# A change to a kernel

A Trainium2 kernel in raw Bass. Each change is traced through the code before it is run; then its result is given, and at the end why.

## The inputs

From the reference program:

~~~python
kernel_name = 'mk_adaln_d1_jaxref_r4_cf4cc1'
~~~

The reference program's inputs, by name, type and shape:

~~~text
L0_attn_x: float32 [4, 2048, 256]
L0_attn_Wq: float32 [256, 256]
L0_attn_Wk: float32 [256, 256]
L0_attn_Wv: float32 [256, 256]
L0_attn_Wo: float32 [256, 256]
L0_ffn_norm_gamma: float32 [256]
L0_ffn_slot_norm_gamma: float32 [256]
L0_ffn_slot_embeds: float32 [8, 128, 256]
L0_ffn_w1: float32 [8, 256, 1024]
L0_ffn_b1: float32 [8, 1024]
L0_ffn_w2: float32 [8, 1024, 256]
L0_ffn_b2: float32 [8, 256]
L0_c: float32 [4, 256]
L0_wmod: float32 [256, 1536]
~~~

## The kernel

This version passes the check below. Parts that the changes do not touch are left out, as marked.

~~~python
import concourse.bass as bass
from concourse import mybir
from contextlib import ExitStack
import numpy as np
B, T, D = 4, 2048, 256
H, HD = 16, 16
P = 128
NT = T // P
NC = 4
CH = T // NC
KD = D // P
E, S, HID = 8, 128, 1024
M = E * S
JH = HID // P
PARTS = 3
Q_PART = [0, 0, 1, 1, 0, 2]
K_PART = [0, 1, 0, 1, 2, 0]
SLOTS = len(Q_PART)
KROWS = SLOTS * HD
BROWS = KROWS + PARTS
MU = 36
NMX = 3
NST = 3
LN_EPS = 1e-5
NEG = -1e30
LOWEST = -3e38
SCALE = HD ** -0.5
CHUNK_OF_QUAD = [0, 1, 1, 2, 2, 2, 3, 3, 3, 3]
FIRST_QUAD = [0, 1, 3, 6]
LAST_QUAD = [0, 2, 5, 9]
SQ = len(CHUNK_OF_QUAD)
UNITS_OF_QUAD = [3 if q in LAST_QUAD else 4 for q in range(SQ)]
FIRST_UNIT = [sum(UNITS_OF_QUAD[:q]) for q in range(SQ)]
SU = sum(UNITS_OF_QUAD)
WEIGH_AFTER = {FIRST_UNIT[q] + 1: q - 1 for q in range(1, SQ)}
EVAC_AFTER = {5: 0, 12: 1, 23: 2}
TURN_AFTER = {2: 3, 8: 0, 15: 1, 26: 2}
ROWS_AFTER = 34
MAXES_AHEAD = 3
MAXES_BY = [min(MU, MAXES_AHEAD + (8 * (u + 1)) // 7) for u in range(SU)]
NEGMAX_AFTER = MAXES_BY.index(MU)
DVE_LINKS_B = 73
def max_units():
    for c in range(NC):
        yield c, "diag", 0, 0
        yield c, "odd", 0, 0
        yield c, "even", 0, 0
        for kc in range(c):
            for r in range(4):
                yield c, "full", r, kc
FIRST_MAX_OF_LATER_HALF = [c for c, *_ in max_units()].index(NC // 2)
def adaln_block(nc, x, Wq, Wk, Wv, Wo, norm_gamma, slot_gamma, slot_embeds, w1, b1, w2, b2, cond, wmod,
                rope_cos, rope_sin, ident_in, mask_in, maskT_in, out):
    f32, bf16 = mybir.dt.float32, mybir.dt.bfloat16
    ALU, ACT, AX = mybir.AluOpType, mybir.ActivationFunctionType, mybir.AxisListType
    assert B & (B - 1) == 0
    x1_park = nc.dram_tensor("x1_park", (B, P, NT * D), f32, kind="Internal").ap()
    nc.disable_value_cache = True
    ctx = ExitStack()
    with ctx:
        def sb(name, shape, dt=f32):
            return ctx.enter_context(nc.sbuf_tensor(name, shape, dt))
        def sem(name):
            return ctx.enter_context(nc.semaphore(name))
        snT = sb("snT", [P, KD, M])
        wqkT = sb("wqkT", [P, KD, 4, P])
        wvT = sb("wvT", [P, KD, D])
        woT = sb("woT", [P, KD, D])
        wogT = sb("wogT", [P, KD, D])
        wmod_sb = sb("wmod_sb", [P, KD, 6 * D])
        modb = sb("modb", [P, 6 * D])
        modcol = sb("modcol", [P, 4])
        ident = sb("ident", [P, P])
        identb = sb("identb", [P, P], bf16)
        maskTb = sb("maskTb", [P, P], bf16)
        maskb = sb("maskb", [P, 4, P], bf16)
        zerosb = sb("zerosb", [P, P], bf16)
        ones = sb("ones", [P, P])
# ... lines 79 to 87 left out
        rnorm = sb("rnorm", [P, NT])
        pm = sb("pm", [P, NT, 5])
        negm = sb("negm", [P, NT])
        negr = sb("negr", [P, NT])
# ... lines 92 to 99 left out
        rcd = sb("rcd", [P, 2])
        diag = sb("diag", [P, 4, P])
        R1 = sb("R1", [P, 16384])
        R2 = sb("R2", [P, 16896])
        R3 = sb("R3", [P, 4112])
        R4 = sb("R4", [P, 4096])
        def view(r, a, n, dt=f32):
            v = r[:, a:a + n]
            return v if dt == f32 else v.bitcast(dt)
        QS = view(R1, 0, 6144, bf16).rearrange("p (s f t) -> p s f t", s=PARTS, f=2)
        KS = view(R1, 6144, 6144, bf16).rearrange("p (s f t) -> p s f t", s=PARTS, f=2)
# ... lines 111 to 114 left out
        vh = [view(R2, 7168 + 512 * i, 512).rearrange("p (t c) -> p t c", c=32) for i in range(3)]
        vall = view(R2, 8704, 4096).rearrange("p (t d) -> p t d", d=D)
        cosT = [view(R2, a, 512) for a in (16384, 12800, 13312, 13824)]
        sinT = [view(R2, 14336 + CH * c, 512) for c in range(NC)]
        xres = view(R2, 12800, 4096).rearrange("p (t d) -> p t d", d=D)
        rope_ab = [view(R2, 4096 * i, 2048).rearrange("p (n t) -> p n t", t=CH) for i in range(2)]
        rope_r = [view(R2, 2048 + 4096 * i, 1024).rearrange("p (f t) -> p f t", f=2) for i in range(2)]
        rope_r2 = [view(R2, 3072 + 4096 * i, 1024).rearrange("p (f t) -> p f t", f=2) for i in range(2)]
        hT = view(R3, 0, 4096).rearrange("p (k t) -> p k t", k=KD)
        xh = view(R1, 12288, 4096).rearrange("p (t d) -> p t d", d=D)
        otok = view(R4, 0, 4096).rearrange("p (t d) -> p t d", d=D)
        OT = hT
        osum = view(R3, 0, NT * (HD + 1)).rearrange("p (t i) -> p t i", i=HD + 1)
        xn = otok
        xnT = hT
        L = view(R1, 0, 16384).rearrange("p (n m) -> p n m", m=M)
        EcT = view(R2, 0, 16384).rearrange("p (e t) -> p e t", e=E)
        unused = view(R2, 16384, 512, bf16)
        negcb = view(R3, 0, 2048)
        negMb = view(R3, 2048, 1024)
        rdb = view(R3, 3072, 1024)
        slotsT = view(R3, 0, 2048).rearrange("p (k m) -> p k m", k=KD)
        eo = view(R3, 2048, E * (D + 1)).rearrange("p (e d) -> p e d", e=E)
        gate_next, gate_sign, gate_mag = (view(R3, D * i, D) for i in range(3))
        NR = 3
        w1s = [view(R1, 4096 * i, 2048).rearrange("p (k h) -> p k h", k=KD) for i in range(NR)]
        w2s = [view(R1, 4096 * i + 2048, 2048).rearrange("p (j d) -> p j d", j=JH) for i in range(NR)]
        b2b = view(R1, 12288, 2048).rearrange("p (e d) -> p e d", e=E)
        hTe = [view(R1, 14336 + 1024 * i, 1024).rearrange("p (j s) -> p j s", j=JH) for i in range(2)]
        x1 = otok
        ps = ctx.enter_context(nc.psum_tensor("ps", [P, 8, 512], f32))
        s_w = sem("weights_loaded")
        s_const = sem("constants_made")
        s_pt = sem("prologue_pe_done")
        s_pe_ = sem("prologue_evacuated")
        s_x = [sem(f"x_loaded{c}") for c in range(NC)]
        s_cs = [sem(f"rope_tables_loaded{c}") for c in range(NC)]
        s_silu = sem("silu_of_batch_ready")
        s_modp = sem("modulation_in_psum")
        s_mod = sem("modulation_ready")
        s_xh = sem("xhat_ready")
        s_tp = sem("transposed_in_psum")
        s_te = sem("transposed_evacuated")
        s_qk = sem("qk_in_psum")
        s_rab = sem("rope_products_ready")
        s_rr = sem("roped_ready")
        s_p0 = sem("first_part_ready")
        s_r2 = sem("first_rest_ready")
        s_p1 = sem("second_part_ready")
        s_p2 = sem("third_part_ready_q")
        s_p2k = sem("third_part_ready_k")
        s_ldf = sem("first_stack_half_loaded")
        s_v = sem("v_in_psum")
        s_vf = sem("v_evacuated")
        s_kone = sem("head_buffers_preset")
        s_ld = [sem(f"stack_loaded{i}") for i in range(3)]
        s_bias = [sem(f"max_rows_loaded{i}") for i in range(3)]
        s_mx = sem("max_block_in_psum")
        s_mxf = sem("max_block_reduced")
        s_nm = sem("negmax_parts_ready")
        s_nt = sem("negmax_transposed")
# ... lines 176 to 231 left out
        def each_head(eng, body):
            body(0, 0, 0)
            with eng.Fori(0, 4) as t:
                for r in (1, 2, 3):
                    body(t * 3 + r, t + r // 3, r % 3)
            for g in (13, 14, 15):
                body(g, g // 3, g % 3)
        s_passed = {id(e): sem(f"passed_{n}") for n, e in enumerate((nc.tensor, nc.vector, nc.gpsimd, nc.sync))}
        def plain(eng):
            eng.sem_inc(s_passed[id(eng)], 1)
        USES = [6, 5, 5]
# ... lines 243 to 247 left out
        pc = view(R1, 4480, 256)
        pmask = view(R1, 4736, 512)
        psq = view(R1, 5248, 256)
        pmaskT = view(R1, 5504, 128)
        @block.sync
        def _(sp):
# ... lines 254 to 263 left out
            sp.dma_start(pc[0:B, :], cond).then_inc(s_w, 16)
            sp.dma_start(pmask, mask_in).then_inc(s_w, 16)
            sp.dma_start(pmaskT, maskT_in).then_inc(s_w, 16)
            sp.dma_start(ident[:, :], ident_in).then_inc(s_w, 16)
            sp.dma_start(wmod_sb[:, :, :], wmod.rearrange("(k p) n -> p k n", p=P)).then_inc(s_w, 16)
            def load_x(i):
                xi = x.rearrange("b (t p) d -> b p t d", p=P)[i].rearrange("o p t d -> p (o t) d")
                for c in range(NC):
                    sp.dma_start(xh[:, 4 * c:4 * c + 4, :], xi[:, 4 * c:4 * c + 4, :]).then_inc(s_x[c], 16)
            load_x(slice(0, 1))
            def load_tables(c):
                sp.dma_start(cosT[c], rope_cos[:, c * CH:(c + 1) * CH]).then_inc(s_cs[c], 16)
                sp.dma_start(sinT[c], rope_sin[:, c * CH:(c + 1) * CH]).then_inc(s_cs[c], 16)
            for c in range(NC):
                load_tables(c)
            nc.sync.sem_inc(s_out, 16)
            with nc.sync.Fori(0, B) as b:
                xb = x.rearrange("b (t p) d -> b p t d", p=P)[bass.ds(b, 1)].rearrange("o p t d -> p (o t) d")
                def load_stack(g, par, tokens=slice(0, T), loaded=None):
                    for j in range(SLOTS):
                        for dst, src, part in ((qst, QS, Q_PART[j]), (kst, KS, K_PART[j])):
                            sp.dma_start(dst[par][16 * j:16 * j + 16, tokens], src[8 * g:8 * g + 8, part, :, tokens]
                                         ).then_inc(loaded or s_ld[par], 16)
                def load_bias(par):
                    sp.dma_start(qst[par][KROWS:BROWS, :], nrow[:, par, :]).then_inc(s_bias[par], 16)
                sp.wait_ge(s_p2, b * 4 + 2)
                sp.wait_ge(s_p2k, b * 4 + 2)
# ... lines 291 to 311 left out
                def load_expert(e):
                    sp.dma_start(w1s[e % NR], w1[e].rearrange("(k p) h -> p k h", p=P)).then_inc(s_ew[e % NR], 16)
                    sp.dma_start(w2s[e % NR], w2[e].rearrange("(j p) d -> p j d", p=P)).then_inc(s_ew[e % NR], 16)
# ... lines 315 to 324 left out
                sp.wait_ge(s_xfree, b + 1)
                plain(nc.sync)
                load_x(bass.ds((b + 1) & (B - 1), 1))
                for c in range(NC):
# ... lines 329 to 335 left out
        def _(pe):
            mm, tr = nc.tensor.matmul, nc.tensor.transpose
            pe.wait_ge(s_w, 16 * 15)
            pe.wait_ge(s_const, 1)
# ... lines 340 to 352 left out
            def modulation(k):
                pe.wait_ge(s_silu, k + 1)
                for n in range(3):
                    for f in range(KD):
                        mm(ps[:, n, :], silubc[:, f, :], wmod_sb[:, f, n * 512:(n + 1) * 512], start=f == 0, stop=f == 1)
                for q in range(4):
                    for f in range(KD):
                        last = mm(ps[:, 3, q:q + 1], wmod_sb[:, f, q * P:(q + 1) * P], silubc[:, f, 0:1],
                                  start=f == 0, stop=f == 1)
                last.then_inc(s_modp, 1)
            modulation(0)
            with nc.tensor.Fori(0, B) as b:
                pe.wait_ge(s_mod, b + 1)
                def transposes(c, src, done):
                    for k in range(KD):
                        pe.wait_ge(s_te, b * 24 + done + 2 * c + k - 1) if c else None
                        for r in range(4):
                            last = tr(ps[:, k, r * P:(r + 1) * P], src[:, 4 * c + r, k * P:(k + 1) * P], ident[:, :])
                        last.then_inc(s_tp, 1)
                pe.wait_ge(s_xh, b * 4 + 1)
                transposes(0, xh, 0)
                for c in range(NC):
                    if c + 1 < NC:
                        pe.wait_ge(s_xh, b * 4 + c + 2)
                        transposes(c + 1, xh, 0)
                    pe.wait_ge(s_te, b * 24 + 2 * c + 2)
                    for qk in range(2):
                        i = 2 * c + qk
                        if c:
                            pe.wait_ge(s_rab, b * 8 + i - 1)
                        for f in range(2):
                            for k in range(KD):
                                last = mm(ps[:, 2 + 2 * qk + f, :], wqkT[:, k, 2 * qk + f, :],
                                          hT[:, k, c * CH:(c + 1) * CH], start=k == 0, stop=k == 1)
                        last.then_inc(s_qk, 1)
                def values(i):
                    if i >= 2:
                        pe.wait_ge(s_vf, b * 8 + i - 1)
                    for r in range(2):
                        t = 2 * i + r
                        for k in range(KD):
                            last = mm(ps[:, 6 + i % 2, r * D:(r + 1) * D], hT[:, k, t * P:(t + 1) * P], wvT[:, k, :],
                                      start=k == 0, stop=k == 1)
                    last.then_inc(s_v, 1)
                def max_unit(G, par, u):
                    c, kind, r, kc = list(max_units())[u]
                    bank = NST + u % NMX
                    q, k = qst[par], kst[par]
                    pe.wait_ge(s_mxf, G * MU + (u + 1))
                    def qt(i):
                        return q[0:KROWS, i * P:(i + 1) * P]
                    if kind == "diag":
                        mm(ps[:, bank, :], identb[:, :], maskb[:, :, :].rearrange("p r t -> p (r t)"),
                           start=True, stop=True)
                        for i in range(4):
                            j = 4 * c + i
                            last = mm(ps[:, bank, i * P:(i + 1) * P], qt(j), k[0:KROWS, j * P:(j + 1) * P],
                                      start=False, stop=True, skip_group_check=True)
                    elif kind == "odd":
                        mm(ps[:, bank, 0:P], qt(4 * c + 1), k[0:KROWS, 4 * c * P:(4 * c + 1) * P], start=True, stop=True)
                        last = mm(ps[:, bank, P:4 * P], qt(4 * c + 3), k[0:KROWS, 4 * c * P:(4 * c + 3) * P],
                                  start=True, stop=True)
                    elif kind == "even":
                        last = mm(ps[:, bank, 0:2 * P], qt(4 * c + 2), k[0:KROWS, 4 * c * P:(4 * c + 2) * P],
                                  start=True, stop=True)
                    else:
                        last = mm(ps[:, bank, :], qt(4 * c + r), k[0:KROWS, kc * CH:(kc + 1) * CH], start=True, stop=True)
                    last.then_inc(s_mx, 1)
                def negmax_rows(G, n_ot):
                    pe.wait_ge(s_nm, G + 1)
                    if n_ot is not None:
                        pe.wait_ge(s_oc, n_ot)
                    plain(nc.tensor)
                    tr(ps[0:PARTS * NT, 7, 0:P // 2].bitcast(bf16), negp[:, :, :].rearrange("p s t -> p (s t)"),
                       identb[:, :]).then_inc(s_nt, 1)
                def score_unit(G, first, par, quad, i):
                    c = CHUNK_OF_QUAD[quad]
                    j0 = 4 * (quad - FIRST_QUAD[c])
                    u = FIRST_UNIT[quad] + i
                    if not (first and u < NST):
                        pe.wait_ge(s_ex, G * SU + (u + 1 - NST))
                    bank = ps[:, u % NST, :]
                    def one(j, at, r, on_diagonal=False):
                        i = mm(bank[:, at:at + CH - r * P], kst[par][0:BROWS, j * P:(j + 1) * P],
                               qst[par][0:BROWS, c * CH + r * P:(c + 1) * CH], start=True, stop=True)
                        if on_diagonal:
                            i = mm(bank[:, at:at + P], identb[:, :], maskTb[:, :], start=False, stop=True,
                                   skip_group_check=True)
                        return i
                    if quad != LAST_QUAD[c]:
                        last = one(j0 + i, 0, 0)
                    elif i == 0:
                        last = one(j0, 0, 0, True)
                    elif i == 1:
                        one(j0 + 1, 0, 1, True)
                        last = one(j0 + 3, 384, 3, True)
                    else:
                        last = one(j0 + 2, 0, 2, True)
                    last.then_inc(s_st, 1)
                def weigh(G, first, par, quad):
# ... lines 453 to 457 left out
                    if quad == 0:
                        pe.wait_ge(s_vh, G + 1)
                        mm(ps[:, 6, :], zerosb[:, :], maskb[:, :, :].rearrange("p r t -> p (r t)"),
                           start=True, stop=True)
                    pe.wait_ge(s_ex, G * SU + (FIRST_UNIT[quad] + UNITS_OF_QUAD[quad]))
                    e = Eb[4 * (quad % 2):4 * (quad % 2) + 4]
                    for r in range(4):
                        src = (e[0], e[1][:, 0:384], e[2][:, 0:256], e[1][:, 384:512])[r] if diagonal else e[r]
                        col = r * P if diagonal else 0
                        last = mm(ps[32 * r:32 * r + 32, 6, col:512], vh[par][:, j0 + r, :], src,
                                  start=(quad == FIRST_QUAD[c] and c > 0), stop=True, skip_group_check=True)
                    last.then_inc(s_pvq, 1)
                def output_transposes(G, c, Gnow, first_of_batch=False):
                    pe.wait_ge(s_ev, G * 4 + (c + 1))
                    pe.wait_ge(s_nc, Gnow + 1)
                    if not first_of_batch:
                        pe.wait_ge(s_oc, G * 4 + c)
                    for r in range(4):
                        last = tr(ps[:, 7, r * P:(r + 1) * P], outT[c % 2][:, r * P:(r + 1) * P], ident[:, :])
                    last.then_inc(s_ot, 1)
# ... lines 478 to 489 left out
                def head(g, gq, par):
                    G = b * 16 + g
# ... lines 492 to 499 left out
                    if not first:
                        weigh(G - 1, False, prv, SQ - 1)
                    if not last_head:
                        max_unit(G + 1, nxt, 2)
# ... lines 504 to 506 left out
                    for quad in range(SQ):
                        for i in range(UNITS_OF_QUAD[quad]):
# ... lines 509 to 515 left out
                            if u in TURN_AFTER:
                                if TURN_AFTER[u] < 3:
                                    output_transposes(G, TURN_AFTER[u], G, first and TURN_AFTER[u] == 0)
                                elif not first:
                                    output_transposes(G - 1, 3, G)
                            if u == ROWS_AFTER and not last_head:
                                negmax_rows(G + 1, G * 4 + 3)
                    if last_head:
                        weigh(G, False, par, SQ - 1)
                        output_transposes(G, 3, G)
                each_head(nc.tensor, head)
# ... lines 527 to 530 left out
                for c in range(NC):
                    pe.wait_ge(s_te, b * 24 + 8 + 2 * c + 2)
                    for pr in range(2):
# ... lines 534 to 536 left out
                        for r in range(2):
                            t = 4 * c + 2 * pr + r
                            for k in range(KD):
                                last = mm(ps[:, 2 + pr, r * D:(r + 1) * D], OT[:, k, t * P:(t + 1) * P], wogT[:, k, :],
                                          start=k == 0, stop=k == 1)
                        last.then_inc(s_pj, 1)
                def turn_xn(c):
                    pe.wait_ge(s_xn, b * 4 + c + 1)
                    for k in range(KD):
                        pe.wait_ge(s_te, b * 24 + 16 + 2 * c + k - (1 if c else k))
                        for r in range(4):
                            last = tr(ps[:, k, r * P:(r + 1) * P], xn[:, 4 * c + r, k * P:(k + 1) * P], ident[:, :])
                        last.then_inc(s_tp, 1)
                def turn_logits(v):
                    c, e = divmod(v, E)
                    pe.wait_ge(s_Lc, b * 16 + 4 * c + 4)
                    if v >= 2:
                        pe.wait_ge(s_ltc, b * 32 + v - 1)
                    for r in range(4):
                        last = tr(ps[:, 2 + v % 2, r * P:(r + 1) * P], L[:, 4 * c + r, e * P:(e + 1) * P], ident[:, :])
                    last.then_inc(s_lt, 1)
                turn_xn(0)
                for n in range(NT):
# ... lines 560 to 563 left out
                    for mh in range(2):
                        for k in range(KD):
                            last = mm(ps[:, 4 + 2 * (n % 2) + mh, :], xnT[:, k, n * P:(n + 1) * P],
                                      snT[:, k, mh * 512:(mh + 1) * 512], start=k == 0, stop=k == 1)
                    last.then_inc(s_L, 1)
# ... lines 569 to 575 left out
                def broadcast(i):
                    pe.wait_ge(s_dg, b * 8 + i + 1)
                    if i >= 2:
                        pe.wait_ge(s_be, b * 8 + i - 1)
                    mm(ps[:, 4 + i % 2, :], ones[:, :], diag[:, :, :].rearrange("p r t -> p (r t)"),
                       start=True, stop=True).then_inc(s_bc, 1)
                pe.wait_ge(s_ltc, b * 32 + 32)
                broadcast(0)
# ... lines 584 to 596 left out
                def hidden(e):
                    pe.wait_ge(s_ew[e % NR], b * 32 * len(range(e % NR, E, NR)) + 32 * (e // NR + 1))
                    if e >= 2:
                        pe.wait_ge(s_g, b * 8 + e - 1)
                    for j in range(JH):
                        for k in range(KD):
                            last = mm(ps[:, 2 * (e % 2) + j // 4, (j % 4) * P:(j % 4 + 1) * P],
                                      w1s[e % NR][:, k, j * P:(j + 1) * P], slotsT[:, k, e * P:(e + 1) * P],
                                      start=k == 0, stop=k == 1)
                    last.then_inc(s_h, 1)
                def expert_out(e):
                    pe.wait_ge(s_g, b * 8 + e + 1)
                    if e >= 2:
                        pe.wait_ge(s_eo, b * 8 + e - 1)
                    for j in range(JH):
                        last = mm(ps[:, 4 + e % 2, 0:D], hTe[e % 2][:, j, :], w2s[e % NR][:, j, :],
                                  start=j == 0, stop=j == JH - 1)
                    last.then_inc(s_y, 1)
# ... lines 615 to 631 left out
        def _(act):
            A = nc.scalar.activation
            act.wait_ge(s_w, 16 * 15)
            A(psq[0:B, :], pc[0:B, :], ACT.Exp, scale=-1.0).then_inc(s_actp, 1)
            act.wait_ge(s_pss, 1)
            A(ssq[:, 0:E], ssq[:, 0:E], ACT.Sqrt).then_inc(s_actp, 1)
# ... lines 638 to 651 left out
            def deviation(c, before):
                act.wait_ge(s_var, before + c + 1)
                A(rstd[:, 4 * c:4 * c + 4], mv[:, 4 * c:4 * c + 4, 1], ACT.Sqrt, bias=epsc[:, 0:1]).then_inc(s_sd, 1)
            for c in range(NC):
                deviation(c, 0)
            with nc.scalar.Fori(0, B) as b:
                act.wait_ge(s_turn, b + 1)
                def parts_of(i):
                    c, qk = divmod(i, 2)
                    dst = (QS, KS)[qk][:, :, :, c * CH:(c + 1) * CH]
                    act.wait_ge(s_rr, b * 8 + i + 1)
                    nc.scalar.copy(dst[:, 0], rope_r[i % 2]).then_inc(s_p0, 1)
                def parts_of2(i):
                    c, qk = divmod(i, 2)
                    dst = (QS, KS)[qk][:, :, :, c * CH:(c + 1) * CH]
                    act.wait_ge(s_r2, b * 8 + i + 1)
                    nc.scalar.copy(dst[:, 1], rope_r2[i % 2]).then_inc(s_p1, 1)
                def hT_chunk(c):
                    for k in range(KD):
                        act.wait_ge(s_tp, b * 24 + 2 * c + k + 1)
                        A(hT[:, k, c * CH:(c + 1) * CH], ps[:, k, :], ACT.Identity, bias=modcol[:, k:k + 1],
                          scale=modcol[:, 2 + k:3 + k]).then_inc(s_te, 1)
                act.wait_ge(s_mod, b + 1)
                hT_chunk(0)
# ... lines 676 to 688 left out
                def evacuate(G, c, early):
                    act.wait_ge(s_pvq, G * SQ + (LAST_QUAD[c] + 1))
                    if not early:
                        act.wait_ge(s_ot, G * 4 + (c - 1))
                    nc.scalar.copy(outT[c % 2], ps[:, 6, :]).then_inc(s_ev, 1)
                def head(g, gq, par):
                    G = b * 16 + g
# ... lines 696 to 698 left out
                    for quad in range(SQ):
                        for i in range(UNITS_OF_QUAD[quad]):
# ... lines 701 to 704 left out
                            act.wait_ge(s_st, G * SU + (u + 1))
                            A(Eb[4 * (quad % 2) + i][:, 0:n], ps[:, u % NST, 0:n], ACT.Exp, scale=SCALE).then_inc(s_ex, 1)
                            if u in EVAC_AFTER:
                                evacuate(G, EVAC_AFTER[u], first and EVAC_AFTER[u] < 2)
# ... lines 709 to 711 left out
                for c in range(NC):
                    for k in range(KD):
                        act.wait_ge(s_tp, b * 24 + 8 + 2 * c + k + 1)
                        nc.scalar.copy(OT[:, k, c * CH:(c + 1) * CH], ps[:, k, :]).then_inc(s_te, 1)
                def norms(c):
                    act.wait_ge(s_h1, b * 4 + c + 1)
                    for r in range(4):
                        t = 4 * c + r
                        last = A(R2[:, t * D:(t + 1) * D], xn[:, t, :], ACT.Square,
                                 accum_out=ssq[:, t:t + 1])
                    last.then_inc(s_osq, 1)
                    act.wait_ge(s_osq, b * 4 + c + 1)
                    A(ssq[:, 4 * c:4 * c + 4], ssq[:, 4 * c:4 * c + 4], ACT.Sqrt).then_inc(s_sq, 1)
                def xnT_chunk(c):
                    act.wait_ge(s_pj, b * 8 + 2 * c + 2)
                    for k in range(KD):
                        act.wait_ge(s_tp, b * 24 + 16 + 2 * c + k + 1)
                        nc.scalar.copy(xnT[:, k, c * CH:(c + 1) * CH], ps[:, k, :]).then_inc(s_te, 1)
                def logits_tile(n):
                    act.wait_ge(s_L, b * 16 + n + 1)
                    buf = 4 + 2 * (n % 2)
                    nc.scalar.copy(L[:, n, :], ps[:, buf:buf + 2, :].rearrange("p n t -> p (n t)")).then_inc(s_Lc, 1)
# ... lines 734 to 746 left out
                def turned_logits(v):
                    act.wait_ge(s_lt, b * 32 + v + 1)
                    c, e = divmod(v, E)
                    nc.scalar.copy(EcT[:, e, c * CH:(c + 1) * CH], ps[:, 2 + v % 2, :]).then_inc(s_ltc, 1)
                for n in range(3, NT):
                    logits_tile(n)
# ... lines 753 to 761 left out
                def broadcast(i):
                    act.wait_ge(s_bc, b * 8 + i + 1)
                    if i < 2:
                        dst = negMb[:, i * 512:(i + 1) * 512]
                    elif i < 6:
                        dst = negcb[:, (i - 2) * 512:(i - 1) * 512]
                    else:
                        dst = rdb[:, (i - 6) * 512:(i - 5) * 512]
                    nc.scalar.copy(dst, ps[:, 4 + i % 2, :]).then_inc(s_be, 1)
# ... lines 771 to 773 left out
                for n in range(NT):
# ... lines 775 to 779 left out
                    if n % 2 == 0:
# ... lines 781 to 783 left out
                        for h in range(2):
                            if e or h:
                                act.wait_ge(s_ld1, b * 16 + 2 * e + h)
                            A(unused, EcT[:, e, h * (T // 2):(h + 1) * (T // 2)], ACT.Exp, bias=negM[:, e:e + 1],
                              accum_out=dsum2[:, e, h:h + 1]).then_inc(s_ld1, 1)
                    if 2 <= n <= 5:
                        broadcast(n)
                broadcast(6)
                broadcast(7)
                def combine_exponential(e):
                    act.wait_ge(s_lsub, b * 8 + e + 1)
                    A(EcT[:, e, :], EcT[:, e, :], ACT.Exp).then_inc(s_ec, 1)
# ... lines 796 to 810 left out
                def store(c):
                    act.wait_ge(s_o, b * 16 + 4 * c + 4)
                    act.dma_start(ob[:, 4 * c:4 * c + 4, :], x1[:, 4 * c:4 * c + 4, :]).then_inc(s_out, 16)
# ... lines 814 to 822 left out
        def _(pool):
            nc.gpsimd.memset(zerosb[:, :], 0.0).then_inc(s_plp, 1)
            nc.gpsimd.memset(ones[:, :], 1.0).then_inc(s_plp, 1)
            with nc.gpsimd.Fori(0, B) as b:
                pool.wait_ge(s_turn, b + 1)
                def third_part_k(c):
                    pool.wait_ge(s_p1, b * 8 + 2 * c + 2)
                    dst = KS[:, :, :, c * CH:(c + 1) * CH]
                    nc.gpsimd.tensor_tensor(out=dst[:, 2], in0=rope_r2[1], in1=dst[:, 1], op=ALU.subtract).then_inc(s_p2k, 1)
                for i in range(8):
# ... lines 833 to 839 left out
                    nc.gpsimd.tensor_tensor(out=r[:, 0, :], in0=ab[:, 0, :], in1=ab[:, 1, :], op=ALU.subtract)
                    nc.gpsimd.tensor_tensor(out=r[:, 1, :], in0=ab[:, 2, :], in1=ab[:, 3, :], op=ALU.add).then_inc(s_rr, 1)
                pool.wait_ge(s_p2, b * 4 + 4)
                pool.wait_ge(s_p2k, b * 4 + 4)
                presets = []
                for i in range(3):
                    presets += [(vh[i][:, :, HD:HD + 1], 1.0), (vh[i][:, :, HD + 1:32], 0.0), (kst[i][KROWS:BROWS, :], 1.0)]
                for n, (dst, value) in enumerate(presets):
                    if n:
                        pool.wait_ge(s_kone, b * 9 + n)
                    plain(nc.gpsimd)
                    nc.gpsimd.memset(dst, value).then_inc(s_kone, 1)
                pool.wait_ge(s_kone, b * 9 + 9)
                pool.wait_ge(s_vf, b * 8 + 8)
                def head_v(G, g, par):
                    plain(nc.gpsimd)
                    nc.gpsimd.tensor_copy(vh[par][:, :, 0:HD], vall[:, :, bass.ds(g * HD, HD)]).then_inc(s_vh, 1)
                head_v(b * 16, 0, 0)
                def head(g, gq, par):
                    G = b * 16 + g
                    last_head = isinstance(g, int) and g == 15
                    if not last_head:
                        if not (isinstance(g, int) and g < 2):
                            pool.wait_ge(s_pvq, (G - 1) * SQ)
                        head_v(G + 1, g + 1, (par + 1) % 3)
                each_head(nc.gpsimd, head)
                for c in range(NC):
                    pool.wait_ge(s_h0, b * 4 + c + 1)
                    v = xn[:, 4 * c:4 * c + 4, :]
                    nc.gpsimd.tensor_tensor(out=v, in0=v, in1=modb[:, 3 * D:4 * D].unsqueeze(1).to_broadcast([P, 4, D]),
                                            op=ALU.add).then_inc(s_h1, 1)
                pool.wait_ge(s_be, b * 8 + 2)
                for n in range(2, NT, 3):
                    nc.gpsimd.tensor_tensor(out=L[:, n, :], in0=L[:, n, :], in1=negMb, op=ALU.add).then_inc(s_edg, 1)
        @block.vector
        def _(dve):
            V = nc.vector
            n_own = {"p": 0, "b": 0}
            def link_p(ins):
                n_own["p"] += 1
                ins.then_inc(s_dvp, 1)
                dve.wait_ge(s_dvp, n_own["p"])
            V.memset(pm[:, :, :], LOWEST)
            V.memset(epsc[:, :], LN_EPS)
            dve.wait_ge(s_w, 16 * 15)
            V.tensor_copy(identb[:, :], ident[:, :])
            V.tensor_copy(maskb[:, :, :].rearrange("p r t -> p (r t)"), pmask)
            V.tensor_copy(maskTb[:, :], pmaskT)
            V.tensor_scalar(gam16[:, :], gam16[:, :], float(D) ** 0.5, None, ALU.mult)
            dve.wait_ge(s_actp, 1)
            link_p(V.tensor_scalar(psq[0:B, :], psq[0:B, :], 1.0, None, ALU.add))
            link_p(V.reciprocal(psq[0:B, :], psq[0:B, :]))
            link_p(V.tensor_tensor(out=pc[0:B, :], in0=pc[0:B, :], in1=psq[0:B, :], op=ALU.mult))
            for e in range(E):
                link_p(V.tensor_tensor(out=psq, in0=pse[:, e, :], in1=pse[:, e, :], op=ALU.mult))
                last = V.reduce_sum(ssq[:, e:e + 1], psq, AX.X)
                if e < E - 1:
                    link_p(last)
            last.then_inc(s_pss, 1)
            dve.wait_ge(s_actp, 2)
            link_p(V.tensor_scalar(rnorm[:, 0:E], ssq[:, 0:E], 1e-12, None, ALU.max))
            link_p(V.reciprocal(rnorm[:, 0:E], rnorm[:, 0:E]))
            link_p(V.tensor_scalar(rnorm[:, 0:E], rnorm[:, 0:E], float(D) ** 0.5, None, ALU.mult))
            for e in range(E):
                last = V.scalar_tensor_tensor(out=pse[:, e, :], in0=pse[:, e, :], scalar=rnorm[:, e:e + 1], in1=psg,
                                              op0=ALU.mult, op1=ALU.mult)
            last.then_inc(s_const, 1)
            V.sem_inc(s_mxf, NMX)
            def silu_columns(k, at):
                for f in range(KD):
                    last = V.tensor_copy(silubc[:, f, :], siluT[:, f, at].to_broadcast([P, P]))
                last.then_inc(s_silu, 1)
            def modulation_out(k, link):
                dve.wait_ge(s_modp, k + 1)
                V.tensor_copy(modb[:, 0:4 * D], ps[:, 0:2, :].rearrange("p n t -> p (n t)"))
                V.tensor_scalar(modb[:, 4 * D:5 * D], ps[:, 2, 0:D], 1.0, None, ALU.add)
                V.tensor_copy(gate_next, ps[:, 2, D:2 * D])
                V.tensor_copy(modcol[:, 0:2], ps[:, 3, 0:2])
                link(V.tensor_scalar(modcol[:, 2:4], ps[:, 3, 2:4], 1.0, None, ALU.add))
            def gate(g, link):
                link(V.tensor_scalar(gate_sign, g, 0.0, 2.0, ALU.is_ge, ALU.mult))
                link(V.scalar_tensor_tensor(out=gate_mag, in0=g, scalar=-1.0, in1=g, op0=ALU.mult, op1=ALU.max))
                link(V.tensor_scalar(gate_mag, gate_mag, 0.25, None, ALU.max))
                link(V.scalar_tensor_tensor(out=g, in0=gate_sign, scalar=-1.0, in1=gate_mag, op0=ALU.add, op1=ALU.mult))
            def gated_projection():
                V.tensor_tensor(out=wogT[:, :, :], in0=woT[:, :, :],
                                in1=modb[:, 2 * D:3 * D].unsqueeze(1).to_broadcast([P, KD, D]),
                                op=ALU.mult).then_inc(s_mod, 1)
            def statistics(src, c, link):
                for r in range(4):
                    t = 4 * c + r
                    last = V.bn_stats(stats[:, t, :], src[:, t, :])
                link(last)
                plain(V)
                for r in range(4):
                    t = 4 * c + r
                    last = V.bn_aggr(mv[:, t, :], stats[:, t, :])
                last.then_inc(s_var, 1)
            def inverse_deviation(c, before, link):
                dve.wait_ge(s_sd, before + c + 1)
                link(V.reciprocal(rstd[:, 4 * c:4 * c + 4], rstd[:, 4 * c:4 * c + 4]))
            def ln1_statistics(c, k, link):
                dve.wait_ge(s_x[c], k * 16 + 16)
                statistics(xh, c, link)
            def ln1_norm(c, k, link):
                inverse_deviation(c, k * 8, link)
                for r in range(4):
                    t = 4 * c + r
                    last = V.tensor_scalar(xh[:, t, :], xh[:, t, :], mv[:, t, 0:1], rstd[:, t:t + 1], ALU.subtract, ALU.mult)
                last.then_inc(s_xh, 1)
# ... lines 950 to 961 left out
            with V.Fori(0, B) as b:
                n_own["b"] = 0
                def link(ins):
                    n_own["b"] += 1
                    ins.then_inc(s_dvb, 1)
                    dve.wait_ge(s_dvb, b * DVE_LINKS_B + n_own["b"])
# ... lines 968 to 980 left out
                    V.tensor_tensor(out=ab[:, 3, :], in0=t2, in1=cc, op=ALU.mult).then_inc(s_rab, 1)
                def rest1(i):
                    c, qk = divmod(i, 2)
                    dst = (QS, KS)[qk][:, :, :, c * CH:(c + 1) * CH]
                    dve.wait_ge(s_p0, b * 8 + i + 1)
                    if i >= 2:
                        dve.wait_ge((s_p2, s_p2k)[qk], b * 4 + c)
                    V.tensor_tensor(out=rope_r2[i % 2], in0=rope_r[i % 2], in1=dst[:, 0], op=ALU.subtract).then_inc(s_r2, 1)
                def rest2(c, qk=0):
                    dst = (QS, KS)[qk][:, :, :, c * CH:(c + 1) * CH]
                    dve.wait_ge(s_p1, b * 8 + 2 * c + qk + 1)
                    V.tensor_tensor(out=dst[:, 2], in0=rope_r2[qk], in1=dst[:, 1], op=ALU.subtract
                                    ).then_inc((s_p2, s_p2k)[qk], 1)
                for i in range(8):
                    rope_products(i)
                    if i >= 1:
                        rest1(i - 1)
                    if i >= 2 and i % 2 == 0:
                        rest2(i // 2 - 1)
                rest2(2, 1)
                rest1(7)
                rest2(3)
                rest2(3, 1)
                dve.wait_ge(s_out, b * 64 + 16)
                units = list(max_units())
                def reduce_unit(G, u):
                    c, kind, r, kc = units[u]
                    bank = NST + u % NMX
                    dve.wait_ge(s_mx, G * MU + (u + 1))
                    mx = lambda o, i: V.tensor_reduce(o, i, AX.X, ALU.max)
                    if kind == "diag":
                        last = mx(pm[:, 4 * c:4 * c + 4, 0], ps[:, bank, :].rearrange("p (r t) -> p r t", t=P))
                    elif kind == "odd":
                        mx(pm[:, 4 * c + 1, 1:2], ps[:, bank, 0:P])
                        last = mx(pm[:, 4 * c + 3, 1:2], ps[:, bank, P:4 * P])
                    elif kind == "even":
                        last = mx(pm[:, 4 * c + 2, 1:2], ps[:, bank, 0:2 * P])
                    else:
                        last = mx(pm[:, 4 * c + r, 2 + kc:3 + kc], ps[:, bank, :])
                    last.then_inc(s_mxf, 1)
                def negmax(G, first_of_batch=False):
                    dve.wait_ge(s_mxf, G * MU + (MU + NMX))
                    if not first_of_batch:
                        dve.wait_ge(s_nt, G)
                    V.tensor_reduce(negm[:, :], pm[:, :, :], AX.X, ALU.max, negate=True).then_inc(s_own_nm, 1)
                    dve.wait_ge(s_own_nm, G * 4 + 1)
                    V.tensor_copy(negp[:, 0, :], negm[:, :]).then_inc(s_own_nm, 1)
                    dve.wait_ge(s_own_nm, G * 4 + 2)
                    V.tensor_tensor(out=negr[:, :], in0=negm[:, :], in1=negp[:, 0, :], op=ALU.subtract).then_inc(s_own_nm, 1)
                    dve.wait_ge(s_own_nm, G * 4 + 3)
                    V.tensor_copy(negp[:, 1, :], negr[:, :]).then_inc(s_own_nm, 1)
                    dve.wait_ge(s_own_nm, G * 4 + 4)
                    V.tensor_tensor(out=negp[:, 2, :], in0=negr[:, :], in1=negp[:, 1, :], op=ALU.subtract).then_inc(s_nm, 1)
                def negrows(G, par):
                    dve.wait_ge(s_nt, G + 1)
                    V.tensor_copy(nrow[:, par, :], ps[0:PARTS * NT, 7, 0:P // 2].bitcast(bf16)).then_inc(s_nc, 1)
                def gather(G, g, c):
                    dve.wait_ge(s_ot, G * 4 + (c + 1))
                    if c == 0 and not (isinstance(g, int) and g == 0):
                        dve.wait_ge(s_on, G)
                    src = ps[:, 7, :].rearrange("p (t q i) -> p t i q", t=4, q=4)[:, :, 0:HD + 1, :]
                    V.tensor_reduce(osum[:, 4 * c:4 * c + 4, :], src, AX.X, ALU.add).then_inc(s_oc, 1)
                    if c == NC - 1:
                        dve.wait_ge(s_oc, G * 4 + 4)
                        V.reciprocal(rden[:, :], osum[:, :, HD]).then_inc(s_own_rd, 1)
                        dve.wait_ge(s_own_rd, G + 1)
                        V.tensor_tensor(out=otok[:, :, bass.ds(g * HD, HD)], in0=osum[:, :, 0:HD],
                                        in1=rden[:, :].unsqueeze(2).to_broadcast([P, NT, HD]), op=ALU.mult).then_inc(s_on, 1)
                for u in range(MU):
                    reduce_unit(b * 16, u)
                negmax(b * 16, True)
                negrows(b * 16, 0)
                def head(g, gq, par):
                    G = b * 16 + g
# ... lines 1055 to 1059 left out
                    for u in range(SU):
# ... lines 1061 to 1065 left out
                        if u in TURN_AFTER:
                            if TURN_AFTER[u] < 3:
                                gather(G, g, TURN_AFTER[u])
                            elif not first:
                                gather(G - 1, g - 1, 3)
                        if u == ROWS_AFTER and not last_head:
# ... lines 1072 to 1076 left out
                def ln2(c):
                    for i in (2 * c, 2 * c + 1):
                        dve.wait_ge(s_pj, b * 8 + i + 1)
                        v = xres[:, 2 * i:2 * i + 2, :].rearrange("p t d -> p (t d)")
                        V.tensor_tensor(out=v, in0=ps[:, 2 + i % 2, :], in1=v, op=ALU.add).then_inc(s_x1, 1)
                    dve.wait_ge(s_te, b * 24 + 8 + 2 * c + 2)
                    dve.wait_ge(s_x1, b * 8 + 2 * c + 2)
# ... lines 1084 to 1092 left out
                def rms(c):
                    dve.wait_ge(s_sq, b * 4 + c + 1)
                    sl = slice(4 * c, 4 * c + 4)
                    link(V.tensor_scalar(rnorm[:, sl], ssq[:, sl], 1e-12, None, ALU.max))
                    link(V.reciprocal(rnorm[:, sl], rnorm[:, sl]))
                    for r in range(4):
                        t = 4 * c + r
                        last = V.scalar_tensor_tensor(out=xn[:, t, :], in0=xn[:, t, :], scalar=rnorm[:, t:t + 1], in1=gam16[:, :],
                                                      op0=ALU.mult, op1=ALU.mult)
                    last.then_inc(s_xn, 1)
# ... lines 1103 to 1107 left out
                def slot_max(v):
                    c, e = divmod(v, E)
                    dve.wait_ge(s_ltc, b * 32 + v + 1)
                    V.tensor_reduce(maxM[:, e, c:c + 1], EcT[:, e, c * CH:(c + 1) * CH], AX.X, ALU.max).then_inc(s_lmx, 1)
                for n in range(NT):
                    dve.wait_ge(s_Lc, b * 16 + n + 1)
                    V.tensor_reduce(negc[:, n:n + 1], L[:, n, :], AX.X, ALU.max, negate=True).then_inc(s_Lm, 1)
                    if n >= 4:
                        slot_max(2 * (n - 4))
# ... lines 1117 to 1119 left out
                def build_diag(col, i):
                    if i:
                        dve.wait_ge(s_bc, b * 8 + i)
                    V.tensor_tensor(out=diag[:, :, :], in0=ident[:, :].unsqueeze(1).to_broadcast([P, 4, P]),
                                    in1=col.unsqueeze(2).to_broadcast([P, 4, P]), op=ALU.mult).then_inc(s_dg, 1)
                dve.wait_ge(s_lmx, b * 33 + 32)
                V.tensor_reduce(negM[:, :], maxM[:, :, :], AX.X, ALU.max, negate=True).then_inc(s_lmx, 1)
                dve.wait_ge(s_lmx, b * 33 + 33)
                build_diag(negM[:, 0:4], 0)
                build_diag(negM[:, 4:8], 1)
                dve.wait_ge(s_be, b * 8 + 2)
                for n in range(NT):
                    if n % 3 != 2:
                        V.tensor_tensor(out=L[:, n, :], in0=L[:, n, :], in1=negMb, op=ALU.add).then_inc(s_eds, 1)
                    if 1 <= n <= 4:
                        build_diag(negc[:, 4 * n - 4:4 * n], n + 1)
                    if n >= 8:
# ... lines 1137 to 1139 left out
                        dve.wait_ge(s_ld1, b * 16 + 2 * e + 2)
                        V.tensor_tensor(out=EcT[:, e, :], in0=EcT[:, e, :], in1=negcb, op=ALU.add).then_inc(s_lsub, 1)
                link(V.tensor_tensor(out=dsum[:, :], in0=dsum2[:, :, 0], in1=dsum2[:, :, 1], op=ALU.add))
                link(V.reciprocal(dsum[:, :], dsum[:, :]))
                build_diag(dsum[:, 0:4], 6)
# ... lines 1145 to 1155 left out
                for e in range(E):
                    dve.wait_ge(s_y, b * 8 + e + 1)
                    V.tensor_tensor(out=eo[:, e, 0:D], in0=ps[:, 4 + e % 2, 0:D], in1=b2b[:, e, :], op=ALU.add).then_inc(s_eo, 1)
                dve.wait_ge(s_eo, b * 8 + 8)
                V.sem_inc(s_xfree, 1)
                dve.wait_ge(s_x1r, b * 16 + 16)
                tmp = [diag[:, 0:2, :].rearrange("p r t -> p (r t)"), diag[:, 2:4, :].rearrange("p r t -> p (r t)")]
                for n in range(NT):
                    dve.wait_ge(s_cm, b * 16 + n + 1)
                    bank = 6 + n % 2
                    link(V.reciprocal(rcd[:, n % 2:n % 2 + 1], ps[:, bank, D:D + 1]))
                    link(V.scalar_tensor_tensor(out=tmp[n % 2], in0=ps[:, bank, 0:D], scalar=rcd[:, n % 2:n % 2 + 1],
                                                in1=modb[:, 5 * D:6 * D], op0=ALU.mult, op1=ALU.mult))
                    V.tensor_tensor(out=x1[:, n, :], in0=x1[:, n, :], in1=tmp[n % 2], op=ALU.add).then_inc(s_o, 1)
                    if n % 3 == 1 and n // 3 < NC:
                        ln1_statistics(n // 3, b + 1, link)
                    elif n % 3 == 2 and n // 3 < NC:
                        ln1_norm(n // 3, b + 1, link)
                    elif n == 3:
                        modulation_out(b + 1, link)
                    elif n == 6:
                        gate(modb[:, 2 * D:3 * D], link)
                    elif n == 9:
                        gate(gate_next, link)
                    elif n == 12:
                        gated_projection()
                dve.wait_ge(s_o, b * 16 + 16)
# ... lines 1183 to 1185 left out
_INS = ["L0_attn_x", "L0_attn_Wq", "L0_attn_Wk", "L0_attn_Wv", "L0_attn_Wo", "L0_ffn_norm_gamma",
        "L0_ffn_slot_norm_gamma", "L0_ffn_slot_embeds", "L0_ffn_w1", "L0_ffn_b1", "L0_ffn_w2", "L0_ffn_b2",
        "L0_c", "L0_wmod"]
def _constants():
    half = HD // 2
    inv_freq = (np.float32(1.0) / np.float32(10000.0) ** (np.arange(half, dtype=np.float32) / np.float32(half))).astype(np.float32)
    ang = (np.arange(T, dtype=np.float32)[None, :] * inv_freq[:, None]).astype(np.float32)
    tri = np.where(np.arange(P)[None, :] <= np.arange(P)[:, None], 0.0, NEG).astype(np.float32)
    ang = np.tile(ang, (H, 1))
    return {"rope_cos": np.cos(ang).astype(np.float32), "rope_sin": np.sin(ang).astype(np.float32),
            "ident": np.eye(P, dtype=np.float32), "mask": np.tile(tri, (1, 4)), "maskT": np.ascontiguousarray(tri.T)}
def kernel(**inputs):
# ... lines 1198 to 1205 left out
    for name, a in given.items():
        arrays[f"in_{name}_dram"] = a
        args.append(nc.dram_tensor(f"in_{name}_dram", a.shape, _mybir.dt.from_np(a.dtype), kind="ExternalInput").ap())
    args.append(nc.dram_tensor("out_0_dram", (B, T, D), _mybir.dt.float32, kind="ExternalOutput").ap())
# ... lines 1210 to 1213 left out
~~~

## The check

Each version is built for the chip and then run in the instruction-level simulator with its race detector on. The run must end, and the outputs must be finite and agree with the reference within bounds. A version can fail by a data race, a semaphore race, a deadlock, NaN or inf, wrong values, a read of memory that it has not written, or a refusal by the build. The simulator fills memory that was never written with NaN and refuses most reads of bytes that still belong to an earlier tile.

## Change 1, to the kernel above

~~~diff
--- before.py
+++ after.py
@@ -42,9 +42,9 @@
 DVE_LINKS_B = 73
 def max_units():
     for c in range(NC):
-        yield c, "diag", 0, 0
-        yield c, "odd", 0, 0
-        yield c, "even", 0, 0
+        yield c, "rows02", 0, 0
+        yield c, "row1", 0, 0
+        yield c, "row3", 0, 0
         for kc in range(c):
             for r in range(4):
                 yield c, "full", r, kc
@@ -142,6 +142,7 @@
         b2b = view(R1, 12288, 2048).rearrange("p (e d) -> p e d", e=E)
         hTe = [view(R1, 14336 + 1024 * i, 1024).rearrange("p (j s) -> p j s", j=JH) for i in range(2)]
         x1 = otok
+        causal = maskb[:, :, :].rearrange("p r t -> p (r t)")
         ps = ctx.enter_context(nc.psum_tensor("ps", [P, 8, 512], f32))
         s_w = sem("weights_loaded")
         s_const = sem("constants_made")
@@ -401,20 +402,16 @@
                     pe.wait_ge(s_mxf, G * MU + (u + 1))
                     def qt(i):
                         return q[0:KROWS, i * P:(i + 1) * P]
-                    if kind == "diag":
-                        mm(ps[:, bank, :], identb[:, :], maskb[:, :, :].rearrange("p r t -> p (r t)"),
-                           start=True, stop=True)
-                        for i in range(4):
-                            j = 4 * c + i
-                            last = mm(ps[:, bank, i * P:(i + 1) * P], qt(j), k[0:KROWS, j * P:(j + 1) * P],
-                                      start=False, stop=True, skip_group_check=True)
-                    elif kind == "odd":
-                        mm(ps[:, bank, 0:P], qt(4 * c + 1), k[0:KROWS, 4 * c * P:(4 * c + 1) * P], start=True, stop=True)
-                        last = mm(ps[:, bank, P:4 * P], qt(4 * c + 3), k[0:KROWS, 4 * c * P:(4 * c + 3) * P],
+                    def row(i, at):
+                        return mm(ps[:, bank, at:at + (i + 1) * P], qt(4 * c + i), k[0:KROWS, 4 * c * P:(4 * c + i + 1) * P],
                                   start=True, stop=True)
-                    elif kind == "even":
-                        last = mm(ps[:, bank, 0:2 * P], qt(4 * c + 2), k[0:KROWS, 4 * c * P:(4 * c + 2) * P],
-                                  start=True, stop=True)
+                    if kind == "rows02":
+                        row(0, 0)
+                        last = row(2, P)
+                    elif kind == "row1":
+                        last = row(1, 0)
+                    elif kind == "row3":
+                        last = row(3, 0)
                     else:
                         last = mm(ps[:, bank, :], qt(4 * c + r), k[0:KROWS, kc * CH:(kc + 1) * CH], start=True, stop=True)
                     last.then_inc(s_mx, 1)
@@ -883,7 +880,8 @@
             V.memset(epsc[:, :], LN_EPS)
             dve.wait_ge(s_w, 16 * 15)
             V.tensor_copy(identb[:, :], ident[:, :])
-            V.tensor_copy(maskb[:, :, :].rearrange("p r t -> p (r t)"), pmask)
+            V.memset(maskb[:, 0:3, :], 0.0)
+            V.tensor_copy(maskb[:, 3, :], pmask[:, 0:P])
             V.tensor_copy(maskTb[:, :], pmaskT)
             V.tensor_scalar(gam16[:, :], gam16[:, :], float(D) ** 0.5, None, ALU.mult)
             dve.wait_ge(s_actp, 1)
@@ -1008,13 +1006,20 @@
                     bank = NST + u % NMX
                     dve.wait_ge(s_mx, G * MU + (u + 1))
                     mx = lambda o, i: V.tensor_reduce(o, i, AX.X, ALU.max)
-                    if kind == "diag":
-                        last = mx(pm[:, 4 * c:4 * c + 4, 0], ps[:, bank, :].rearrange("p (r t) -> p r t", t=P))
-                    elif kind == "odd":
-                        mx(pm[:, 4 * c + 1, 1:2], ps[:, bank, 0:P])
-                        last = mx(pm[:, 4 * c + 3, 1:2], ps[:, bank, P:4 * P])
-                    elif kind == "even":
-                        last = mx(pm[:, 4 * c + 2, 1:2], ps[:, bank, 0:2 * P])
+                    def masked(i, at):
+                        w = (i + 1) * P
+                        return V.tensor_tensor_reduce(out=ps[:, bank, at:at + w], in0=ps[:, bank, at:at + w], in1=causal[:, CH - w:CH],
+                                                      scale=1.0, scalar=LOWEST, op0=ALU.add, op1=ALU.max,
+                                                      accum_out=pm[:, 4 * c + i, 0:1])
+                    if kind != "full":
+                        plain(V)
+                    if kind == "rows02":
+                        masked(0, 0)
+                        last = masked(2, P)
+                    elif kind == "row1":
+                        last = masked(1, 0)
+                    elif kind == "row3":
+                        last = masked(3, 0)
                     else:
                         last = mx(pm[:, 4 * c + r, 2 + kc:3 + kc], ps[:, bank, :])
                     last.then_inc(s_mxf, 1)
~~~

### Trace

1. The diff, hunk by hunk.
- `max_units`: the three chunk-local kinds become `rows02`, `row1`, `row3`. The count per chunk is unchanged.
- `causal`: a new name for the flat 512-column view of `maskb` (SBUF, bf16).
- `max_unit` on TensorE: `row(i, at)` writes `(i+1)*P` columns of bank `NST + u % NMX` (banks 3 to 5). The matmul that added the mask is gone.
- DVE prologue: `maskb` blocks 0 to 2 become 0.0, and block 3 takes `pmask[:, 0:P]`.
- `reduce_unit`: a `tensor_tensor_reduce` in place on the PSUM bank, with `causal` as second input and `accum_out` in `pm[:, 4c+i, 0:1]`. A `plain(V)` precedes it.

2. Do the counts still match `MU = 36`? Each chunk gives 3 local units plus 4c full units: 3, 7, 11, 15, which sum to 36. The first unit of chunk 2 is at 3 + 7 = 10, and `FIRST_MAX_OF_LATER_HALF` is computed from c only, so it is still 10. Units 0 to 9 reach query and key tile 7 at most, columns below 1024, so they stay within the first half of the stack. `MAXES_BY` and `NEGMAX_AFTER` do not depend on kinds.

3. Does each row cover the right keys? With c=0: row 0 uses key columns 0:128, row 1 uses 0:256, row 2 uses 0:384, row 3 uses 0:512. With c=3, row 3: query tile 15, keys 1536:2048. Each row has all its in-chunk keys up to and including the diagonal tile. Earlier chunks come from the `full` units, columns 2+kc. Coverage is complete.

4. Bank layout. `rows02`: row 0 fills 0:128, row 2 fills 128:512, total 512 fp32, exactly one 2 KiB bank. `row1` fills 256 and `row3` fills 512. Both matmuls in `rows02` use `start=True`. Does the second destroy the first? The Trainium skill's PSUM page says the first-matmul flag clears written bits over the bank and not data. Neither product accumulates afterwards, so row 0's data stands.

5. Does the mask line up? For i=0, w=128: `causal[:, 384:512]` is block 3, the triangle. For i=1, w=256: 256:512 is block 2 (zero) then block 3. For i=2, w=384: two zero blocks then the triangle. For i=3, all 512: three zero blocks then the triangle. The triangle falls on the last key tile, which is tile 4c+i, the diagonal. `tri` allows column <= row, with query on the partition, and `mask` is `tri` tiled four times, so the first P columns are the whole triangle. NEG in bf16 is a finite value near -1e30.

6. What does the reduction produce? (in0 + in1) scaled by 1.0, with max starting from LOWEST = -3e38. Each query has its own diagonal key unmasked, so the maximum is an ordinary score. LOWEST fits fp32. No infinity arises from adding -1e30 to a score.

7. Which `pm` columns are read? `negmax` reduces all five. Column 0 is written for each of the 16 tiles by exactly one masked call: per chunk i = 0, 2, 1, 3. Column 1 is no longer written, but `V.memset(pm[:, :, :], LOWEST)` wrote it. Columns 2+kc for kc >= c also keep LOWEST. No stale value from another head remains in column 0, since it is rewritten per head.

8. Other readers of `maskb`. `weigh` at quad 0 multiplies `zerosb` by the whole view: zero times 0 or about -1e30 is zero, so bank 6 is still zeroed with its bits set. The matmul start is kept. The score path masks with `maskTb`, unchanged. The left-out lines of `weigh` and `head` cannot be judged.

9. Who writes `maskb` before its first read? DVE memsets and copies after the `s_w` wait, all four blocks. TensorE waits `s_const`, incremented by a later DVE instruction, on a strict FIFO queue. DVE itself now reads `causal`: between lie many `link_p` waits on later DVE completions, starting with the `psq` chain, so the write is done well before. The memset and copy touch disjoint blocks.

10. Operand legality. The PSUM page allows VectorE one tensor input from PSUM; in0 is PSUM, in1 is SBUF, accepted. The output in PSUM is fp32, satisfying the 4-byte write rule. The accumulator output is a [P,1] fp32 SBUF slice. Input and output coincide element by element in the same order, and the two-port mode is out of reach for a two-source op.

11. The wait placement. `dve.wait_ge(s_mx, G*MU + u+1)` carries a register-valued threshold; `plain(V)` puts a sequencer increment on `s_passed` between it and the reduce. Could that let the reduce run early? The wait precedes both in the DVE stream, so the reduce is issued only after it. `plain(V)` uses `id(nc.vector)`, a key present in `s_passed`, as `statistics` does. No printed line waits on `s_passed`, so extra increments satisfy nothing.

12. Is the bank handed back safely, now that DVE also writes it? Unit u on TensorE waits `s_mxf >= G*MU + u + 1`, with NMX = 3 preset. G=0: u=0 needs 1, passes; u=3 needs 4, so unit 0 is reduced; u=35 needs 36, so unit 32 is reduced. For G=1, u=0 needs 37: 34 units done, unit 33 used bank 3, as will unit 0. In `rows02` only the second masked call increments, but DVE is FIFO and both precede the increment. TensorE meanwhile works on other banks; completion order of matmuls is stated, so the increment on row 2 also covers row 0.

13. In `rows02`, do the two masked calls clash? They touch columns 0:128 and 128:512, and `pm` tiles 4c and 4c+2. The shared accumulator is restarted from `scalar`, and its read belongs to each instruction in order. `negmax` waits `s_mxf >= G*MU + 39`, all 36 plus 3, before reading `pm`; the next head's writes follow it on DVE with several `s_own_nm` waits between.

14. Deadlock? Each unit still gives one `s_mx` and one `s_mxf`, in the same places. `DVE_LINKS_B` counts `link` calls, and none is added.

15. Weighing. No step found a fault. The riskiest new access is the in-place PSUM write by `tensor_tensor_reduce`, closed by `last.then_inc(s_mxf, 1)` against TensorE's `s_mxf` wait. Some doubt stays on how the builder treats that instruction with mixed dtypes. The forecast is a pass.

Verdict before the run: it passes the check (chance of passing: 80 in 100).

### Result

The version passed the check. It also gave the right result on a Trainium2 chip.

## Why change 1 passed

A near version failed with a data race:

~~~text
RaceCondition: Single-core race (core 0)
WRITE(R3) without proper synchronization with prior op READ(R3) which is PE instruction #136, but this WRITE is only synchronized with PE instructions through #135.
Prior Instruction I-1004 :  PE Matmult wait:S[v_evacuated]>=R[PE_tmp_1001] out=[dt.float32@ps_set+3072:[[4096, 128], [1, 256]]] in=[dt.float32@wvT_set:[[512, 128], [1, 256]], dt.float32@R3_set+1024:[[4112, 128], [1, 128]]] start_tensor_calc=True stop_tensor_calc=False tile_size=(128, 128) tile_position=(0, 0) 
[cut]
~~~

From that version to this one:

~~~diff
--- before.py
+++ after.py
@@ -143,5 +143,4 @@
         hTe = [view(R1, 14336 + 1024 * i, 1024).rearrange("p (j s) -> p j s", j=JH) for i in range(2)]
         x1 = otok
-        seen = [view(R3, 512 + 256 * i, 256, bf16) for i in range(4)]
         causal = maskb[:, :, :].rearrange("p r t -> p (r t)")
         ps = ctx.enter_context(nc.psum_tensor("ps", [P, 8, 512], f32))
@@ -1010,5 +1009,5 @@
                     def masked(i, at):
                         w = (i + 1) * P
-                        return V.tensor_tensor_reduce(out=seen[i][:, 0:w], in0=ps[:, bank, at:at + w], in1=causal[:, CH - w:CH],
+                        return V.tensor_tensor_reduce(out=ps[:, bank, at:at + w], in0=ps[:, bank, at:at + w], in1=causal[:, CH - w:CH],
                                                       scale=1.0, scalar=LOWEST, op0=ALU.add, op1=ALU.max,
                                                       accum_out=pm[:, 4 * c + i, 0:1])
~~~

`tensor_tensor_reduce` must write its full elementwise result somewhere, although only `accum_out` in `pm` is used. Here `out=ps[:, bank, at:at + w]` puts that result in the bank the DVE already holds. `dve.wait_ge(s_mx, G * MU + (u + 1))` comes after both products of `rows02`. TensorE refills the bank only past `pe.wait_ge(s_mxf, G * MU + (u + 1))`, preset by NMX = 3. The refill uses `start=True`, so the masked leftovers are not added.

The near version wrote to `seen[i]`, at R3 columns 512 + 256·i. R3 also holds `hT`, which `values(i)` reads. The message names a Matmult with output at ps+3072 (bank 6, first half) and input at R3+1024, 128 columns: `values(4)`, tile 8, k=0. `seen[2]` starts at 1024, and its 384 bf16 elements fill 192 fp32 columns, to 1216, so the overlapping write is likely `masked(2, P)`. The wait behind that write reached only PE #135; the read is #136. `s_mx` proves its max unit finished, not a value matmul issued later.

The deciding rule comes from the message and code: a scratch output must be ordered against the other instructions that read aliased bytes too, and the wait for its input may not cover them. The skill's PSUM page permits the destination: VectorE may write fp32 there, with at most one PSUM tensor input.

The trace in hindsight. The forecast was right. Step 12 decided it: the in-place PSUM write sits between the `s_mx` wait and the `s_mxf` release. Its counts recompute: u=3 needs 4, u=35 needs 36, and G=1, u=0 needs 37, which proves units 0 to 33 reduced and so bank 3 free. Steps 4, 5 and 7 close the layout, the mask offsets and the unused `pm` column 1. Step 6's operator order, step 13's "restarted from `scalar`" and step 15's mixed-dtype doubt rested on assumed behaviour of the instruction; the passing check and the correct chip result show only that they did no harm here, and with `scale=1.0` the place of the scaling cannot matter. Step 8 left the unprinted parts of `weigh` and `head` unjudged.

To carry over. When a reduction is replaced by an instruction that also writes a full elementwise output, check who else reads the bytes of that discarded output under any other view name, and whether the wait in front of it covers those readers or only the producer of its input.
